# A change to a kernel

A Trainium2 kernel in raw Bass. Each change is traced through the code before it is run; then its result is given, and at the end why.

## The inputs

The reference program's inputs, by name, type and shape:

~~~text
x: float32 [32, 128, 128]
ctx_1024: float32 [32, 77, 128]
mask_BxS2_bk0: bool [32, 77]
L0_attn_w_qkv: float32 [384, 128]
L0_attn_w_out: float32 [128, 128]
L0_xattn_Wk: float32 [128, 128]
L0_xattn_Wv: float32 [128, 128]
L0_xattn_bv: float32 [128]
L0_xattn_Wq: float32 [128, 128]
L0_xattn_bq: float32 [128]
L0_xattn_Wo: float32 [128, 128]
L0_xattn_bo: float32 [128]
L0_ffn_router_kernel_DE: float32 [128, 8]
L0_ffn_kernel_gating_EDF: float32 [8, 128, 256]
L0_ffn_kernel_up_EDF: float32 [8, 128, 256]
L0_ffn_kernel_down_EFD: float32 [8, 256, 128]
L1_attn_P_q: float32 [16, 128, 64]
L1_attn_P_k: float32 [16, 128, 64]
L1_attn_P_v: float32 [16, 128, 64]
L1_attn_P_o: float32 [16, 128, 64]
L1_xattn_Wq: float32 [128, 128]
L1_xattn_bq: float32 [128]
L1_xattn_Wk: float32 [128, 128]
L1_xattn_bk: float32 [128]
L1_xattn_Wv: float32 [128, 128]
L1_xattn_bv: float32 [128]
L1_xattn_Wo: float32 [128, 128]
L1_xattn_bo: float32 [128]
L1_ffn_gate_w: float32 [128, 8]
L1_ffn_w1: float32 [8, 128, 512]
L1_ffn_b1: float32 [8, 512]
L1_ffn_w2: float32 [8, 512, 128]
L1_ffn_b2: float32 [8, 128]
L1_ffn_gamma: float32 [128]
L1_ffn_beta: float32 [128]
L2_attn_ln_g: float32 [128]
L2_attn_ln_b: float32 [128]
L2_attn_in_proj_w: float32 [512, 128]
L2_attn_conv_w: float32 [256, 1, 4]
L2_attn_conv_b: float32 [256]
L2_attn_x_proj_w: float32 [96, 256]
L2_attn_dt_proj_w: float32 [256, 64]
L2_attn_dt_proj_b: float32 [256]
L2_attn_A_log: float32 [256, 16]
L2_attn_D: float32 [256]
L2_attn_out_proj_w: float32 [128, 256]
L2_attn_dim_reduce_w: float32 [128, 256]
L2_attn_dim_reduce_b: float32 [128]
L2_attn_glu_w: float32 [256, 128]
L2_attn_glu_b: float32 [256]
L2_xattn_wq: float32 [128, 128]
L2_xattn_bq: float32 [128]
L2_xattn_wk: float32 [128, 128]
L2_xattn_bk: float32 [128]
L2_xattn_wv: float32 [128, 128]
L2_xattn_bv: float32 [128]
L2_xattn_wo: float32 [128, 128]
L2_xattn_bo: float32 [128]
L2_ffn_gate_w: float32 [128, 8]
L2_ffn_w0: float32 [128, 128]
L2_ffn_b0: float32 [128]
L2_ffn_w1: float32 [128, 128]
L2_ffn_b1: float32 [128]
L3_attn_Wq: float32 [128, 128]
L3_attn_bq: float32 [128]
L3_attn_Wk: float32 [128, 128]
L3_attn_bk: float32 [128]
L3_attn_Wv: float32 [128, 128]
L3_attn_bv: float32 [128]
L3_attn_Wo: float32 [128, 128]
L3_attn_bo: float32 [128]
L3_xattn_Wq: float32 [128, 128]
L3_xattn_Wkv: float32 [256, 128]
L3_xattn_Wout: float32 [128, 128]
L3_xattn_bout: float32 [128]
L3_ffn_w1: float32 [512, 128]
L3_ffn_conv_w: float32 [512, 1, 3]
L3_ffn_conv_b: float32 [512]
L3_ffn_w2: float32 [128, 512]
~~~

## The kernel

This version passes the check below. Parts that the changes do not touch are left out, as marked.

~~~python
from contextlib import ExitStack
import numpy as np
import concourse.bass as bass
from concourse import mybir
ALU = mybir.AluOpType
ACT = mybir.ActivationFunctionType
AX = mybir.AxisListType
F32 = mybir.dt.float32
BF16 = mybir.dt.bfloat16
U32 = mybir.dt.uint32
U8 = mybir.dt.uint8
B, T, D, C = 32, 128, 128, 77
NB = 4
STREAMS = 2
PASSES = B // (NB * STREAMS)
N = NB * T
NC_ = NB * C
H, DH = 16, 8
# ... lines 19 to 21 left out
DI, NS, DTR, DC = 256, 16, 64, 4
HID = 512
# ... lines 24 to 27 left out
PRE_D = 17
NESTED = ("L1f", "L2a")
LAST = 12
SCRATCH = 10304
ROWS = 128
USED = 72
# ... lines 34 to 49 left out
    half = DH // 2
# ... lines 51 to 54 left out
    return np.repeat(cos, H, axis=0), np.repeat(sin, H, axis=0)
def maximum_picker():
    out = np.zeros((128, H), np.float32)
    for part in range(3):
# ... lines 59 to 118 left out
    p["L3f"] = {"w1": w["L3_ffn_w1"].T, "conv": k_tiles(w["L3_ffn_conv_w"].reshape(HID, 3)),
                "convb": k_tiles(w["L3_ffn_conv_b"][:, None]), "w2": k_tiles(w["L3_ffn_w2"].T)}
# ... lines 121 to 133 left out
    def value(self, signal, name, i, ahead=0, by=1):
# ... lines 135 to 138 left out
SIGNALS = dict(
    mask="DVE: the masked keys' row of a stream",
    top="DVE: maxima of scores", top_p="Pool: a step of the maxima's parts", top_t="PE: transposed maxima",
# ... lines 142 to 148 stand in the diff
    scores="PE: scores", shift="DVE: a step of the softmax's shift", prob="ACT: exponentials",
    prob_d="DVE: masked products of the linear attention",
    turn="PE: transposed probabilities", turned="ACT: they are in SBUF", pv="PE: probabilities times values",
# ... lines 152 to 164 stand in the diff
    rb1="an odd pair of rows of B is on all partitions",
    wq="query parts are in DRAM", wk="key parts are in DRAM", wm="the masked keys' row is in DRAM",
    rq0="query stacks, heads 0 to 3", rq1="query stacks, heads 4 to 7",
# ... lines 168 to 173 left out
def declare(nc, ins, out, cols, rows, ctx):
    m = SharedNames()
    m.ins, m.out, m.cols, m.rows = ins, out, cols, rows
    def sb(name, shape, dt=F32):
        return ctx.enter_context(nc.sbuf_tensor("sb_" + name, shape, dt))
    m.W = {st: sb("weights_" + st, [128, width]) for st, (width, _) in cols.items()}
    m.brow3 = sb("bias_rows", [128, 128], BF16)
# ... lines 181 to 186 left out
    m.wsc = sb("wsc", [128, 8])
    m.carrier = sb("carrier", [128, 6])
    m.xin = [sb(f"xin{s}", [128, NB, D]) for s in range(STREAMS)]
    m.x = [sb(f"x{s}", [128, NB, D]) for s in range(STREAMS)]
    m.xn = [sb(f"xn{s}", [128, NB, D]) for s in range(STREAMS)]
    m.xT = [sb(f"xT{s}", [128, N]) for s in range(STREAMS)]
    m.ctxT = [sb(f"ctxT{s}", [128, NC_]) for s in range(STREAMS)]
    m.st = [sb(f"st{s}", [128, NB, 6]) for s in range(STREAMS)]
# ... lines 195 to 200 stand in the diff
    m.pick = sb("pick", [128, H], BF16)
    m.zerob = sb("zerob", [128, 128], BF16)
    m.topp = [sb(f"topp{s}", [128, ROWS], BF16) for s in range(STREAMS)]
    m.topT = [sb(f"topT{s}", [128, 2, T], BF16) for s in range(STREAMS)]
    def dram(name, n):
        return [nc.dram_tensor(f"{name}{s}", (ROWS, H, n), BF16, kind="Internal").ap() for s in range(STREAMS)]
    m.dq, m.dk = dram("query_parts", N), dram("key_parts", N)
    m.db = [nc.dram_tensor(f"state_rows{s}", [NS, N], F32, kind="Internal").ap() for s in range(STREAMS)]
    m.dkc, m.dkm = dram("context_key_parts", NC_), dram("masked_key_parts", NC_)
    m.bank = [[ctx.enter_context(nc.psum_tensor(f"bank{s}{k}", [128, 512], F32)) for k in range(4)]
              for s in range(STREAMS)]
    m.sem = [{name: ctx.enter_context(nc.semaphore(f"s_{name}{s}")) for name in [*SIGNALS, *LANDINGS]}
             for s in range(STREAMS)]
    m.s_w = {st: ctx.enter_context(nc.semaphore("s_w_" + st)) for st in cols}
    m.s_rows = ctx.enter_context(nc.semaphore("s_rows"))
    m.s_xin = [ctx.enter_context(nc.semaphore(f"s_xin{s}")) for s in range(STREAMS)]
    m.s_ctx = [ctx.enter_context(nc.semaphore(f"s_ctx{s}")) for s in range(STREAMS)]
    m.s_mask = [ctx.enter_context(nc.semaphore(f"s_mask_in{s}")) for s in range(STREAMS)]
    m.s_out = [ctx.enter_context(nc.semaphore(f"s_stored{s}")) for s in range(STREAMS)]
    m.s_pre_d = ctx.enter_context(nc.semaphore("s_pre_d"))
    m.s_pre_a = ctx.enter_context(nc.semaphore("s_pre_a"))
    m.s_pre_pe = ctx.enter_context(nc.semaphore("s_pre_pe"))
    m.s_pre_p = ctx.enter_context(nc.semaphore("s_pre_p"))
    m.s_fill = ctx.enter_context(nc.semaphore("s_fill"))
    return m
def cut(t, at, *shape):
    n = int(np.prod(shape))
    v = t[:, at:at + n]
    if len(shape) == 2:
        return v.rearrange("p (a b) -> p a b", b=shape[1])
    if len(shape) == 3:
        return v.rearrange("p (a b c) -> p a b c", b=shape[1], c=shape[2])
    return v
class Attention:
    def __init__(self, m, key):
        self.key, self.m = key, m
# ... lines 237 to 244 left out
        self.scale = float(self.dh) ** -0.5
# ... lines 246 to 250 left out
        self.early = [t for t, x in enumerate(self.tiles(0)) if self.ctx and x[0][0] in "kv"]
        tiles = self.tiles(0)
        self.main = [t for t in range(len(tiles)) if t not in self.early]
        self.before = 0.5 * len(self.main) + 1.2
    def time(self, tick):
        whole = self.before + self.period * self.blocks + 1
# ... lines 257 to 272 left out
    def w(self, name, lo=0, hi=None):
        at, width = self.col[name]
# ... lines 275 to 282 left out
        at = 8192 if self.wide else 4096
# ... lines 284 to 302 left out
    def tiles(self, block):
# ... lines 304 to 311 left out
        for n, dst in (("q", self.q), ("k", self.k)):
            bias = self.w(n + "b") if n + "b" in self.col else None
# ... lines 314 to 321 left out
        last = {}
# ... lines 323 to 339 left out
def attention_project_pe(pe, g, m, A, free, block, t):
# ... lines 341 to 343 left out
    bank = m.bank[s][k]
    g.wait_free(pe, free, s, k)
    src = m.ctxT[s] if kind[0] == "C" or (kind[0] == "V" and A.ctx) else m.xT[s]
# ... lines 347 to 356 left out
        last = pe.matmul(bank[:, 0:n], w, src[:, 0:n], start=True, stop=True)
    last.then_inc(*g.one("proj", (A.key, block, t)))
    free[s, k] = (A.taker(t, kind), (A.key, block, t))
# ... lines 360 to 365 left out
def attention_pe(pe, g, m, A, free):
# ... lines 367 to 375 left out
    def output(block):
# ... lines 377 to 389 left out
        free[s, 3] = ("x_upd", (A.key, block))
# ... lines 391 to 412 left out
        free[s, 2] = ("turned", (A.key, block, u))
# ... lines 414 to 423 left out
        free[s, 3] = ("norm", (A.key, block, u, "n"))
# ... lines 425 to 448 left out
def attention_project_act(act, g, m, A, block, t):
    s = g.s
    name, kind, _w, bias, dst = A.tiles(block)[t]
# ... lines 452 to 454 left out
    bank = m.bank[s][A.bank(t)]
# ... lines 456 to 459 left out
        for half in range(2):
# ... lines 461 to 484 left out
        act.activation(A.p(s, k), A.p(s, k), ACT.Exp, scale=A.scale)\
# ... lines 486 to 519 left out
        name, kind, _w, bias, dst = A.tiles(block)[t]
        me = (A.key, block, t)
        bank = m.bank[s][A.bank(t)]
# ... lines 523 to 602 left out
        self.key, self.m = key, m
# ... lines 604 to 610 left out
        self.scale = float(DH) ** -0.5
# ... lines 612 to 615 left out
        self.before = 7.0 if self.ctx else 10.0 if self.rotated else 9.0
        self.last = self.units + self.pv_lag + 2
        self.early = ["k", "v"] if self.ctx else []
        self.main = ["q"] if self.ctx else ["q", "qs", "k", "ks", "v"] if self.rotated else ["q", "k", "v"]
        self.bank = {}
# ... lines 621 to 654 left out
        at, width = self.col[name]
# ... lines 656 to 676 left out
        at = 8768 if name == "q" else 9536
        return cut(self.m.big[s], at, 768).bitcast(BF16)[:, 0:3 * n].rearrange("p (i n) -> p i n", n=n)
    def whole(self, s, name, k=0):
        return cut(self.m.big[s], (0 if name == "q" else 4096) + 512 * k, N if name == "q" else self.n)
# ... lines 681 to 698 left out
    bank = m.bank[s][k]
    src = m.ctxT[s] if A.ctx and name != "q" else m.xT[s]
# ... lines 701 to 708 left out
        free[s, k] = ("proj_a", (A.key, "v"))
    else:
        n = A.n if name[0] == "k" else N
        last = pe.matmul(bank[:, 0:n], A.w(name), src[:, 0:n], start=True, stop=True)
        free[s, k] = ("proj_d", (A.key, name, "turned" if A.rotated else "phi" if A.linear else "rest"))
# ... lines 714 to 732 left out
        bank = A.psum(s, ("scores", u))
# ... lines 734 to 750 left out
        bank = A.psum(s, ("shifted", u))
# ... lines 752 to 767 left out
        bank = m.bank[s][3]
# ... lines 769 to 776 left out
        free[s, 3] = ("heads", (A.key, u // 4))
# ... lines 778 to 784 left out
        free[s, k] = ("norm", (A.key, group, "n"))
# ... lines 786 to 792 left out
        free[s, k] = ("ctx_a", (A.key, 0, 0))
# ... lines 794 to 803 left out
        free[s, 3] = ("x_upd", (A.key, 0))
# ... lines 805 to 834 left out
    bank = m.bank[s][A.bank["v"]]
    act.activation(A.v(s)[:, :, :, 0:DH], bank[0:A.Tk, :].rearrange("p (b h d) -> p b h d", b=NB, d=DH), ACT.Copy)\
       .then_inc(*g.one("proj_a", (A.key, "v")))
def heads_high_act(act, g, m, A, name):
    s = g.s
    parts = A.parts(s, name)
    if A.linear or A.rotated:
# ... lines 842 to 845 left out
        ins = act.activation(parts[:, 0, :], A.whole(s, name), ACT.Copy)
    else:
        act.wait_ge(*g.at("proj", (A.key, name)))
        src = m.bank[s][A.bank[name]][:, 0:parts.shape[2]]
        if A.bias(name) is None:
            ins = act.activation(parts[:, 0, :], src, ACT.Copy)
        else:
            ins = act.activation(parts[:, 0, :], src, ACT.Identity, bias=A.bias(name))
# ... lines 854 to 867 left out
def heads_act(act, g, m, A):
# ... lines 869 to 879 left out
    def probabilities(u):
# ... lines 881 to 883 left out
        act.activation(A.pT(s, u).rearrange("p a b -> p (a b)"), A.psum(s, ("shifted", u))[0:A.Tk, :], ACT.Exp,
                       scale=A.scale).then_inc(*g.one("prob", (A.key, u)))
# ... lines 886 to 927 left out
def heads_rest_dve(dve, g, m, A, name):
    s = g.s
    parts = A.parts(s, name)
    dve.wait_ge(*g.at("proj_a", (A.key, name, "high")))
    if A.linear or A.rotated:
        ins = dve.tensor_tensor(A.whole(s, name), A.whole(s, name), parts[:, 0, :], ALU.subtract)
    else:
        src = m.bank[s][A.bank[name]][:, 0:parts.shape[2]]
        if A.bias(name) is None:
            ins = dve.tensor_tensor(A.whole(s, name), src, parts[:, 0, :], ALU.subtract)
        else:
            ins = dve.scalar_tensor_tensor(out=A.whole(s, name), in0=src, scalar=A.bias(name), in1=parts[:, 0, :],
# ... lines 940 to 943 left out
    parts = A.parts(s, name)
# ... lines 945 to 956 left out
def heads_dve(dve, g, m, A, base):
# ... lines 958 to 1003 left out
    def add():
        dve.wait_ge(*g.at("out", (A.key, 0)))
        src = m.x
        if base is m.xin:
            dve.wait_ge(*g.context_at())
            src = base
# ... lines 1010 to 1056 left out
        top, rest, parts, me = A.top(s, group), A.rest(s), m.topp[s], (A.key, group)
# ... lines 1058 to 1060 left out
        pool.tensor_tensor(parts[:, 0:H], top, m.const["ones"][:, 0:H], ALU.mult).then_inc(*g.one("top_p", me + ("high",)))
# ... lines 1062 to 1064 left out
        pool.tensor_tensor(parts[:, H:2 * H], rest, m.const["ones"][:, 0:H], ALU.mult).then_inc(*g.one("top_p", me + ("mid",)))
# ... lines 1066 to 1071 left out
    dst = A.dram(s, name)[0:USED].rearrange("(i j d) h n -> (d h) i j n", i=3, j=3)
# ... lines 1073 to 1105 left out
def norm_dve(dve, g, m, key, src, dst, made=None):
    s = g.s
    yield 0.0 if made is None else 0.02
    if made is not None:
        dve.wait_ge(*g.at("ln_xn", made))
# ... lines 1111 to 1115 left out
        last = dve.bn_stats(m.st[s][:, b, :], src[s][:, b, :])
# ... lines 1117 to 1120 left out
    for b in range(NB):
        last = dve.bn_aggr(m.mv[s][:, b, :], m.st[s][:, b, :])
    last.then_inc(*g.one("ln_aggr", key))
    yield 0.004 if made is None else 0.024
# ... lines 1125 to 1142 stand in the diff
    if key == "L3f":
        pe.wait_ge(*g.at("ff_d", "r3"))
    else:
        pe.wait_ge(*g.at("ln_xn", (key + "i" if key in NESTED else key)))
    g.wait_free(pe, free, s, 2)
    for b in range(NB):
        last = pe.transpose(m.bank[s][2][:, b * T:(b + 1) * T], src[s][:, b, :], m.const["ident"])
    last.then_inc(*g.one("ln_tr", key))
    free[s, 2] = ("ln_xT", key)
def turn_act(act, g, m, key, gain=None, shift=None):
# ... lines 1153 to 1155 left out
    if gain is None:
        act.activation(m.xT[s][:, :], m.bank[s][2][:, :], ACT.Copy).then_inc(*g.one("ln_xT", key))
# ... lines 1158 to 1160 left out
class Router:
    def __init__(self, m, key):
        self.m, self.key = m, key
        at = m.cols[key][1]["r"][0]
        self.w = m.W[key][:, at:at + E]
    def part(self, s, at, *shape):
        return cut(self.m.small[s], at, *shape)
# ... lines 1168 to 1175 left out
        last = pe.matmul(m.bank[s][3][:, E * b:E * b + E], m.xT[s][:, b * T:(b + 1) * T], R.w,
                         start=True, stop=True)
    last.then_inc(*g.one("rt_pe", R.key))
    free[s, 3] = ("rt_d", (R.key, "shift"))
# ... lines 1180 to 1224 left out
        last = dve.max(top(s)[:, b, :], p(s)[:, b, :])
# ... lines 1226 to 1230 left out
        last = dve.max_index(m.idx[s][:, b, :], top(s)[:, b, :], p(s)[:, b, :])
# ... lines 1232 to 1240 left out
        step("one", dve.tensor_scalar(a2(s), a1(s), 1.0, None, ALU.add))
# ... lines 1242 to 1283 left out
        self.m, self.key = m, key
# ... lines 1285 to 1289 left out
        at = self.col[name][0]
        return self.m.W[self.key][:, at + lo:at + hi]
    def h(self, s, e, f):
        return cut(self.m.big[s], 2048 * (e % 2) + 512 * f, N)
# ... lines 1294 to 1311 left out
        free[s, 0] = ("ff_a", (X.key, "cwT"))
# ... lines 1313 to 1319 left out
        free[s, 3] = ("dn_d", (X.key, "b2"))
# ... lines 1321 to 1409 left out
class Mamba:
    def __init__(self, m):
        self.m, self.key = m, "L2a"
        self.col = m.cols["L2a"][1]
    def w(self, name, lo=0, hi=None):
        at, width = self.col[name]
# ... lines 1416 to 1430 left out
    def y1(self, s):
        return cut(self.m.big[s], 5424, N)
    def h(self, s, k):
        return self.m.xn[s].rearrange("p b d -> p (b d)") if k == 3 else cut(self.m.big[s], 6448 + 512 * k, N)
    def rest(self, s):
        return cut(self.m.big[s], 5424, N)[0:96]
    def rows(self, s):
# ... lines 1438 to 1447 stand in the diff
        return self.h(s, 1)[0:DTR]
    def mo(self, s, way):
        return self.m.xT[s][:, :] if way == 0 else self.dl(s, 0)
    def at(self, way, part):
        return 0.06 + 0.45 * (way + part)
    def scan_at(self, way, n, part=0.0):
        return self.at(way, 0.15 + 0.8 * (n + part) / NS)
# ... lines 1455 to 1457 left out
def mamba_pe(pe, g, m, M, free):
    s = g.s
    for k in range(4):
        yield 0.05 + 0.001 * k
        pe.wait_ge(*g.at("ln_xT", "L2a"))
# ... lines 1463 to 1465 left out
        free[s, k] = ("mb_d", ("xi", k)) if k < 2 else ("mb_a", ("sz", k - 2))
    for way in range(2):
# ... lines 1468 to 1471 left out
        for half in range(2):
# ... lines 1473 to 1475 left out
        free[s, 0] = ("mb_d", ("rest", way))
        g.wait_free(pe, free, s, 1)
        for half in range(2):
# ... lines 1479 to 1481 left out
        free[s, 1] = ("mb_a", ("dtT", way))
        yield M.at(way, 0.05)
        pe.wait_ge(*g.at("mb_a", ("dtT", way)))
        for half in range(2):
# ... lines 1486 to 1490 left out
        def spread(n):
            row = n + NS
            if n == 0:
                pe.wait_ge(*g.at("mb_d", ("parts", way)))
# ... lines 1495 to 1501 stand in the diff
            yield M.scan_at(way, n, 0.6)
            pe.wait_ge(*g.at("sc_d", (way, n, "out", 0)))
# ... lines 1504 to 1510 left out
        free[s, 2] = ("mb_d", ("yd", way, 0))
        free[s, 3] = ("sc_d", (way, NS - 1, "scan", 1))
        yield M.at(way, 0.98)
        free[s, 0] = ("sc_d", (way, NS - 1, "scan", 0))
        g.wait_free(pe, free, s, 0)
        for half in range(2):
# ... lines 1517 to 1520 left out
        free[s, 0] = ("mb_a", ("mo", way))
# ... lines 1522 to 1524 left out
    for way in range(2):
        last = pe.matmul(m.bank[s][1][:, :], M.w("dim", 128 * way, 128 * way + 128), M.mo(s, way),
                         start=way == 0, stop=way == 1)
    last.then_inc(*g.one("mb_pe", "dim"))
    free[s, 1] = ("mb_a", "gelu")
    yield 0.975
    pe.wait_ge(*g.at("mb_a", "gelu"))
    row = m.rows["glu"]
    for pair in range(2):
        bank = m.bank[s][2 + pair]
# ... lines 1535 to 1544 left out
def mamba_act(act, g, m, M):
    s = g.s
    for half in range(2):
# ... lines 1548 to 1551 left out
    for way in range(2):
        for half in range(2):
# ... lines 1554 to 1558 left out
        act.activation(M.rows(s), m.bank[s][0][96:96 + NS, :], ACT.Copy).then_inc(*g.one("mb_a", ("rows", way)))
        act.wait_ge(*g.at("mb_pe", ("xdt", way)))
        act.activation(M.dtT(s), m.bank[s][1][0:DTR, :], ACT.Copy).then_inc(*g.one("mb_a", ("dtT", way)))
        for half in range(2):
# ... lines 1563 to 1566 left out
        for half in range(2):
# ... lines 1568 to 1571 left out
        for n in range(NS):
            for half in range(2):
# ... lines 1574 to 1577 left out
                else:
                    act.wait_ge(*g.at("sc_d", (way, n - 1, "scan", half)))
# ... lines 1580 to 1592 stand in the diff
    yield 0.967
    act.wait_ge(*g.at("mb_pe", "dim"))
    act.activation(M.u(s, 0), m.bank[s][1][:, :], ACT.Gelu, bias=M.w("dimb"))\
# ... lines 1596 to 1602 left out
def mamba_pool(pool, g, m, M):
    s = g.s
    yield 0.04
    for half in range(2):
        for at in (0, T + 3):
            last = pool.memset(M.xi(s, half)[:, :, at:at + 3], 0.0)
    last.then_inc(*g.one("proj_p", ("L2a", "pad")))
    for way in range(2):
        for n in range(NS):
            for half in range(2):
# ... lines 1613 to 1621 left out
                elif n >= 2:
                    pool.wait_ge(*g.at("sc_y1", (way, n - 2)))
                pool.tensor_tensor(M.h(s, 2 * (n % 2) + half), M.b_rows(s, n // 2)[:, n % 2, :], M.du(s, half), ALU.mult)\
                    .then_inc(*g.one("sc_in", (way, n, half)))
            if n >= 1:
                yield M.scan_at(way, n - 1, 1.2)
                mamba_sum(pool, g, M, way, n - 1)
        yield M.scan_at(way, NS - 1, 1.2)
# ... lines 1630 to 1645 stand in the diff
        yield M.at(way, 0.05)
        sp.wait_ge(*g.at("mb_a", ("rows", way)))
        sp.dma_start(m.db[s], M.rows(s)).then_inc(*g.landing("wb", way))
        for pair in range(NS // 2):
# ... lines 1650 to 1652 left out
            elif pair >= 2:
                yield M.scan_at(way, 2 * pair - 3, 0.1)
                sp.wait_ge(*g.at("sc_in", (way, 2 * pair - 3, 1)))
            sp.dma_start(M.b_rows(s, pair), m.db[s][None, 2 * pair:2 * pair + 2, :].to_broadcast([128, 2, N]))\
              .then_inc(*g.landing("rb%d" % (pair % 2), (way, pair)))
def mamba_dve(dve, g, m, M):
    s = g.s
    for half in range(2):
# ... lines 1661 to 1665 left out
    dve.wait_ge(*g.at("proj_p", ("L2a", "pad")))
    dve.tensor_tensor(m.x[s][:, :, :], m.x[s][:, :, :], m.xn[s][:, :, :], ALU.add)\
       .then_inc(*g.one("x_upd", ("L2a", "res")))
    for way in range(2):
        for j in range(DC):
            for half in range(2):
                yield M.at(way, 0.005 * j)
                at = j if way == 0 else 6 - j
                src = M.xi(s, half)[:, :, at:at + T]
                dst = M.timed(M.u(s, half), way)
                tap = M.w("conv", DC * half + j, DC * half + j + 1)
                if j == 0:
                    dve.wait_ge(*g.at("mb_d", ("xi", half)))
                    ins = dve.tensor_scalar(dst, src, tap, None, ALU.mult)
                else:
                    dve.wait_ge(*g.at("mb_d", ("conv", way, half, j - 1)))
                    ins = dve.scalar_tensor_tensor(out=dst, in0=src, scalar=tap, in1=dst,
# ... lines 1683 to 1727 left out
        for n in range(NS):
            for half in range(2):
                yield M.scan_at(way, n, 0.1 + 0.5 * half)
                if n == 0 and half == 0:
                    dve.wait_ge(*g.at("mb_d", ("parts", way)))
                    dve.memset(M.y1(s), 0.0).then_inc(*g.one("mb_d", ("clear", way)))
                dve.wait_ge(*g.at("sc_da", (way, n, half)))
                dve.wait_ge(*g.at("sc_in", (way, n, half)))
# ... lines 1736 to 1745 stand in the diff
        for half in range(2):
            yield M.at(way, 0.96)
            dve.wait_ge(*g.at("sc_in", (way, NS - 1, half)))
            dve.wait_ge(*g.at("sc_y" if half == 0 else "sc_y1", (way, NS - 1)))
            dve.scalar_tensor_tensor(out=M.timed(M.du(s, half), way),
# ... lines 1751 to 1753 left out
                                     op0=ALU.mult, op1=ALU.add).then_inc(*g.one("mb_d", ("yd", way, half)))
# ... lines 1755 to 1804 left out
class Quantised:
# ... lines 1806 to 1808 left out
    def w(self, name, lo=0, hi=None):
        at, width = self.col[name]
# ... lines 1811 to 1868 left out
def quantised_act(act, g, m, Q):
    s = g.s
    for j in range(4):
        yield 0.06 + 0.01 * j
        act.wait_ge(*g.at("ff_pe", ("h", j)))
        act.activation(Q.hp(s, j)[:, :, 1:T + 1], m.bank[s][j % 2][:, :].rearrange("p (b t) -> p b t", t=T),
                       ACT.Copy).then_inc(*g.one("ff_a", ("h", j)))
    for j in range(4):
        yield 0.16 + 0.06 * j
        act.wait_ge(*g.at("ff_d", ("conv", j, 2)))
        act.activation(Q.hs(s, j), Q.hs(s, j), ACT.Silu, bias=Q.w("convb", j, j + 1))\
           .then_inc(*g.one("ff_a", ("hs", j)))
    for b in range(NB):
        yield Q.time(b, 0.85)
        act.wait_ge(*g.at("ff_pe", ("back", b)))
        act.activation(Q.qT(s)[:, :, b * T:(b + 1) * T],
                       m.bank[s][2][:, :].bitcast(BF16)[:, 0:512].rearrange("p (j t) -> p j t", t=T),
                       ACT.Copy).then_inc(*g.one("ff_a", ("qT", b)))
def quantised_pool(pool, g, m, Q):
    s = g.s
    yield 0.04
# ... lines 1890 to 1896 stand in the diff
        last.then_inc(*g.one("ff_d", name))
    def after(name):
        dve.wait_ge(*g.at("ff_d", name))
    yield 0.02
    dve.wait_ge(*g.at("ln_xn", "L3f"))
# ... lines 1902 to 1931 left out
def quantised_dve(dve, g, m, Q):
    s = g.s
    for j in range(4):
        for tap in range(3):
            yield 0.12 + 0.06 * j + 0.01 * tap
# ... lines 1937 to 1943 stand in the diff
                ins = dve.scalar_tensor_tensor(out=Q.hs(s, j), in0=src, scalar=w, in1=Q.hs(s, j),
                                               op0=ALU.mult, op1=ALU.add)
            ins.then_inc(*g.one("ff_d", ("conv", j, tap)))
    for b in range(NB):
        def step(name, last):
            last.then_inc(*g.one("ff_d", (name, b)))
        def after(name):
            dve.wait_ge(*g.at("ff_d", (name, b)))
        yield Q.time(b, 0.0)
        dve.wait_ge(*g.at("ff_pe", ("tok", b)))
# ... lines 1954 to 1998 left out
    def start(self, i, ahead, before):
        self.i, self.ahead, self.before = i, ahead, before
        if before is None:
            self.made, self.free = {}, {}
    def at(self, signal, name):
        return self.m.sem[self.s][signal], self.numbers.value(signal, name, self.i, self.ahead)
    def one(self, signal, name):
        self.made[signal] = self.made.get(signal, 0) + 1
        self.numbers.count(signal, name, self.made[signal])
        return self.m.sem[self.s][signal], 1
# ... lines 2009 to 2021 left out
ORDER = ["L0a", "L0x", "L0f", "L1a", "L1x", "L1f", "L2a", "L2x", "L2f", "L3a", "L3x", "L3f"][:LAST]
# ... lines 2023 to 2027 left out
def in_turn(first, second):
    streams = [first, second]
    due = [next(st, None) for st in streams]
    while due != [None, None]:
        s = min((t, s) for s, t in enumerate(due) if t is not None)[1]
        due[s] = next(streams[s], None)
def last_step(m, key):
    if key in ("L0f", "L1f"):
        return "dn_d", (key, E - 1)
    if key == "L2f":
        return "dn_d", (key, 1)
    if key in ("L2a", "L3f"):
        return "x_upd", key
    return "x_upd", (key, 3 if key == "L1a" else 0)
def run_sublayers(engine, m, g, keys, i, ahead, sublayer, start=0.0):
# ... lines 2043 to 2075 stand in the diff
    A = {key: Attention(m, key) for key in ("L0x", "L1a")}
    S = {key: Heads(m, key) for key in HEADS}
    R = {key: Router(m, key) for key in ("L0f", "L1f", "L2f")}
    X = {key: Experts(m, key) for key in ("L0f", "L1f")}
    M = Mamba(m)
    Q = Quantised(m)
    at = m.cols["const"][1]
    m.const = {n: m.W["const"][:, a:a + width] for n, (a, width) in at.items()}
    inner = [t[:, :].rearrange("p (b d) -> p b d", d=D) for t in m.xT]
    quantised = [Q.xq(s) for s in range(STREAMS)]
    with nc.Block() as block:
        @block.tensor
        def _(pe):
            def sublayer(g, key):
                free = g.free
                pe.wait_ge(m.s_w[key], 16)
# ... lines 2092 to 2106 left out
                    yield from mamba_pe(pe, g, m, M, free)
                if key == "L2f":
                    yield from maps_pe(pe, g, m, free)
# ... lines 2110 to 2116 stand in the diff
                act.wait_ge(m.s_w[key], 16)
                if key in A:
# ... lines 2119 to 2125 stand in the diff
                    yield from turn_act(act, g, m, key)
                if key in A:
                    yield from attention_act(act, g, m, A[key])
# ... lines 2129 to 2135 left out
                    yield from mamba_act(act, g, m, M)
                if key == "L2f":
                    yield from maps_act(act, g, m)
# ... lines 2139 to 2145 stand in the diff
                dve.wait_ge(m.s_w[key], 16)
                base = m.xin if key == "L0a" else m.x
                if key in S:
# ... lines 2149 to 2163 left out
                    yield from mamba_dve(dve, g, m, M)
                if key == "L2f":
                    yield from maps_dve(dve, g, m)
# ... lines 2167 to 2173 stand in the diff
                yield from norm_pool(pool, g, m, key)
                if key in NESTED:
                    yield from norm_pool(pool, g, m, key + "i")
# ... lines 2177 to 2180 left out
                if key == "L2a":
                    yield from mamba_pool(pool, g, m, M)
# ... lines 2183 to 2189 stand in the diff
                lo = (i * STREAMS + s) * NB
                sp.dma_start(m.xin[s][:, :, :], m.ins["x"][lo:lo + NB].rearrange("b t d -> t b d"))\
                  .then_inc(m.s_xin[s], 16)
            def load_context(i, s):
# ... lines 2194 to 2209 stand in the diff
                    yield from heads_early_sp(sp, g, m, S[key])
                if key == "L0a" and number >= 1:
# ... lines 2212 to 2218 left out
                if key == "L0a" and number + 1 < PASSES:
                    yield 1.0
                    sp.wait_ge(*g.at("x_upd", ("L0a", 0)))
                    load_x(number + 1, s)
                if key == ORDER[-1]:
                    yield 1.0
                    lo = (number * STREAMS + s) * NB
# ... lines 2226 to 2233 stand in the diff
    with ExitStack() as ctx:
        m = declare(nc, ins, out, cols, rows, ctx)
        numbers = Numbers(known)
# ... lines 2237 to 2257 stand in the diff
    dve.tensor_tensor(m.sel3[0:32, :], ident[0:32, 0:32], ident[0:32, 32:64], ALU.add)
    dve.tensor_tensor(m.sel3[32:64, :], ident[32:64, 32:64], ident[32:64, 0:32], ALU.add)
    dve.tensor_tensor(m.sel3[64:96, :], ident[64:96, 64:96], ident[64:96, 0:32], ALU.add)
# ... lines 2261 to 2279 stand in the diff
    dve.wait_ge(m.s_pre_d, made + 2)
    made += 2
    for k in range(2):
        dve.tensor_scalar(w[k], w[k], m.wsc[:, 4 + k:5 + k], ROUND, ALU.mult, ALU.add).then_inc(m.s_pre_d, 1)
        dve.wait_ge(m.s_pre_d, made + 1)
        dve.tensor_scalar(w[k], w[k], ROUND, 1.0, ALU.subtract, ALU.min).then_inc(m.s_pre_d, 1)
        dve.wait_ge(m.s_pre_d, made + 2)
        if k == 0:
            dve.tensor_scalar(w[0], w[0], -1.0, m.wsc[:, 2:3], ALU.max, ALU.mult).then_inc(m.s_pre_d, 1)
# ... lines 2289 to 2328 stand in the diff
    w = {k: np.asarray(v) for k, v in inputs.items()}
    blocks = layouts(w)
# ... lines 2331 to 2350 left out
    for _ in range(2):
        nc = bacc.Bacc("TRN2", target_bir_lowering=False, num_devices=1)
        ins = {n: nc.dram_tensor(n, a.shape, U8 if n == "mask" else F32, kind="ExternalInput").ap()
# ... lines 2354 to 2358 left out
~~~

## The check

Each version is built for the chip and then run in the instruction-level simulator with its race detector on. The run must end, and the outputs must be finite and agree with the reference within bounds. A version can fail by a data race, a semaphore race, a deadlock, NaN or inf, wrong values, a read of memory that it has not written, or a refusal by the build. The simulator fills memory that was never written with NaN and refuses most reads of bytes that still belong to an earlier tile.

## Change 1, to the kernel above

~~~diff
--- before.py
+++ after.py
@@ -142,7 +142,8 @@
     top_a="ACT: they are in SBUF",
     heads="ACT: a group's unnormalised results are in SBUF", back="PE: they are transposed back",
     x_upd="DVE has updated the residual", ln_stat="DVE: statistics", ln_aggr="DVE: mean and variance",
-    ln_var="DVE: variance + eps", ln_rstd="Pool: reciprocal deviation", ln_xn="DVE: normalised tile",
+    ln_var="DVE: variance + eps", ln_rstd="Pool: reciprocal deviation",
+    ln_off="Pool: minus the mean in deviations", ln_xn="ACT: normalised tile",
     ln_tr="PE: transposed normalised tile", ln_xT="ACT: it is in SBUF",
     proj="PE: a projection is in PSUM", proj_a="ACT has taken a projection", proj_d="DVE has taken a projection",
     proj_p="Pool has finished a projection or cleared Mamba's edges",
@@ -152,13 +153,11 @@
     norm="DVE: a step of the normalisation", ctx_tr="PE: transposed heads", ctx_a="ACT: they are in SBUF",
     out="PE: output projection",
     rt_pe="PE: router", rt_d="DVE: router", rt_a="ACT: router",
-    ff_pe="PE: hidden tile or its parts", ff_a="ACT: hidden tile or its parts",
-    ff_d="DVE: hidden tile or its parts", dn_pe="PE: expert's output",
+    ff_pe="PE: hidden tile", ff_a="ACT: hidden tile", ff_d="DVE: hidden tile", dn_pe="PE: expert's output",
     dn_d="DVE: expert's output added",
     mb_pe="PE: Mamba", mb_a="ACT: Mamba", mb_d="DVE: Mamba",
     sc_bc="PE: a row of C on all partitions", sc_da="ACT: decay", sc_d="DVE: scan", sc_y="PE: state added to y",
-    sc_in="Pool: a state's input", sc_c="ACT: a row of C is in SBUF", sc_out="Pool: state times C",
-    sc_y1="Pool: state added to the second half's y",
+    sc_in="Pool: a state's input", sc_y1="Pool: state added to the second half's y",
 )
 LANDINGS = dict(
     wb="rows of B are in DRAM", rb0="an even pair of rows of B is on all partitions",
@@ -195,6 +194,8 @@
     m.mv = [sb(f"mv{s}", [128, NB, 2]) for s in range(STREAMS)]
     m.ve = [sb(f"ve{s}", [128, NB]) for s in range(STREAMS)]
     m.rs = [sb(f"rs{s}", [128, NB]) for s in range(STREAMS)]
+    m.nm = [sb(f"nm{s}", [128, NB]) for s in range(STREAMS)]
+    m.minus = sb("minus", [128, NB])
     m.small = [sb(f"small{s}", [128, 256]) for s in range(STREAMS)]
     m.idx = [sb(f"idx{s}", [128, NB, 8], U32) for s in range(STREAMS)]
     m.big = [sb(f"big{s}", [128, SCRATCH]) for s in range(STREAMS)]
@@ -1125,18 +1126,25 @@
     dve.wait_ge(*g.at("ln_aggr", key))
     dve.tensor_scalar(m.ve[s][:, :], m.mv[s][:, :, 1], EPS, None, ALU.add)\
        .then_inc(*g.one("ln_var", key))
-    yield 0.01 if made is None else 0.03
-    dve.wait_ge(*g.at("ln_rstd", key))
-    for b in range(NB):
-        last = dve.tensor_scalar(dst[s][:, b, :], src[s][:, b, :], m.mv[s][:, b, 0:1], m.rs[s][:, b:b + 1],
-                                 ALU.subtract, ALU.mult)
-    last.then_inc(*g.one("ln_xn", key))
 def norm_pool(pool, g, m, key):
     s = g.s
     yield 0.03 if key in (k + "i" for k in NESTED) else 0.01
+    pool.wait_ge(*g.at("ln_aggr", key))
+    pool.tensor_tensor(m.nm[s][:, :], m.mv[s][:, :, 0], m.minus[:, :], ALU.mult)
     pool.wait_ge(*g.at("ln_var", key))
     pool.tensor_tensor(m.rs[s][:, :], m.ve[s][:, :], m.const["neghalf"], ALU.pow)\
         .then_inc(*g.one("ln_rstd", key))
+    pool.wait_ge(*g.at("ln_rstd", key))
+    pool.tensor_tensor(m.nm[s][:, :], m.nm[s][:, :], m.rs[s][:, :], ALU.mult)\
+        .then_inc(*g.one("ln_off", key))
+def norm_act(act, g, m, key, src, dst, made=None):
+    s = g.s
+    yield 0.01 if made is None else 0.03
+    act.wait_ge(*g.at("ln_off", key))
+    for b in range(NB):
+        last = act.activation(dst[s][:, b, :], src[s][:, b, :], ACT.Identity, bias=m.nm[s][:, b:b + 1],
+                              scale=m.rs[s][:, b:b + 1])
+    last.then_inc(*g.one("ln_xn", key))
 def turn_pe(pe, g, m, key, src, free):
     s = g.s
     yield 0.04
@@ -1438,10 +1446,6 @@
         return self.h(s, 2)[96:96 + NS]
     def b_rows(self, s, pair):
         return cut(self.m.big[s], 8192 + 1024 * (pair % 2), 2, N)
-    def c_row(self, s):
-        return cut(self.m.big[s], 5936, N)
-    def on_pool(self, n):
-        return n % 2 != 1
     def mid(self, s):
         return cut(self.m.big[s], 5936, 256).bitcast(BF16)[0:96]
     def dtT(self, s):
@@ -1495,7 +1499,7 @@
             g.wait_free(pe, free, s, 1)
             pe.matmul(m.bank[s][1][:, :], m.sel3[0:96, row:row + 1].to_broadcast([96, 128]), M.parts(s),
                       start=True, stop=True).then_inc(*g.one("sc_bc", (way, n)))
-            free[s, 1] = ("sc_d", (way, n, "out", 0 if M.on_pool(n) else 1))
+            free[s, 1] = ("sc_d", (way, n, "out", 1))
         yield M.at(way, 0.13)
         spread(0)
         for n in range(NS):
@@ -1580,13 +1584,6 @@
                 act.activation(M.dA(s, half), M.dl(s, half), ACT.Exp,
                                scale=m.Aneg[:, NS * half + n:NS * half + n + 1])\
                    .then_inc(*g.one("sc_da", (way, n, half)))
-            if M.on_pool(n):
-                yield M.at(way, 0.135) if n == 0 else M.scan_at(way, n - 1, 1.15)
-                act.wait_ge(*g.at("sc_bc", (way, n)))
-                last = [k for k in range(n) if M.on_pool(k)][-1:]
-                if last:
-                    act.wait_ge(*g.at("sc_out", (way, last[0])))
-                act.activation(M.c_row(s), m.bank[s][1][:, :], ACT.Copy).then_inc(*g.one("sc_c", (way, n)))
         yield M.at(way, 0.99)
         act.wait_ge(*g.at("mb_pe", ("out", way)))
         act.activation(M.mo(s, way), m.bank[s][0][:, :], ACT.Copy).then_inc(*g.one("mb_a", ("mo", way)))
@@ -1630,16 +1627,9 @@
         mamba_sum(pool, g, M, way, NS - 1)
 def mamba_sum(pool, g, M, way, n):
     s = g.s
-    h = M.h(s, 2 * (n % 2) + 1)
-    if M.on_pool(n):
-        pool.wait_ge(*g.at("sc_c", (way, n)))
-        pool.wait_ge(*g.at("sc_d", (way, n, "scan", 1)))
-        pool.tensor_tensor(h, M.c_row(s), h, ALU.mult).then_inc(*g.one("sc_out", (way, n)))
-        pool.wait_ge(*g.at("sc_out", (way, n)))
-    else:
-        pool.wait_ge(*g.at("sc_d", (way, n, "out", 1)))
+    pool.wait_ge(*g.at("sc_d", (way, n, "out", 1)))
     pool.wait_ge(*g.at("mb_d", ("clear", way)) if n == 0 else g.at("sc_y1", (way, n - 1)))
-    pool.tensor_tensor(M.y1(s), M.y1(s), h, ALU.add).then_inc(*g.one("sc_y1", (way, n)))
+    pool.tensor_tensor(M.y1(s), M.y1(s), M.h(s, 2 * (n % 2) + 1), ALU.add).then_inc(*g.one("sc_y1", (way, n)))
 def mamba_sp(sp, g, m, M):
     s = g.s
     for way in range(2):
@@ -1736,10 +1726,8 @@
                 h = M.h(s, 2 * (n % 2) + half)
                 dve.tensor_tensor_scan(h, M.dA(s, half), h, 0.0, ALU.mult, ALU.add)\
                    .then_inc(*g.one("sc_d", (way, n, "scan", half)))
-                if half == 1 and M.on_pool(n):
-                    continue
                 yield M.scan_at(way, n, 0.35 + 0.5 * half)
-                dve.wait_ge(*(g.at("sc_c", (way, n)) if M.on_pool(n) else g.at("sc_bc", (way, n))))
+                dve.wait_ge(*g.at("sc_bc", (way, n)))
                 dve.wait_ge(*g.at("sc_d", (way, n, "scan", half)))
                 dve.tensor_tensor(h, m.bank[s][1][:, :], h, ALU.mult)\
                    .then_inc(*g.one("sc_d", (way, n, "out", half)))
@@ -1890,7 +1878,7 @@
     for j in range(4):
         for at in (0, T + 1):
             last = pool.memset(Q.hp(s, j)[:, :, at:at + 1], 0.0)
-    last.then_inc(*g.one("proj_p", ("L3f", "pad")))
+    last.then_inc(*g.one("proj_p", "pad"))
 def quantise_tokens_dve(dve, g, m, Q):
     s = g.s
     def step(name, last):
@@ -1937,7 +1925,7 @@
             src, w = Q.hp(s, j)[:, :, tap:tap + T], Q.w("conv", 3 * j + tap, 3 * j + tap + 1)
             if tap == 0:
                 dve.wait_ge(*g.at("ff_a", ("h", j)))
-                dve.wait_ge(*g.at("proj_p", ("L3f", "pad")))
+                dve.wait_ge(*g.at("proj_p", "pad"))
                 ins = dve.tensor_scalar(Q.hs(s, j), src, w, None, ALU.mult)
             else:
                 dve.wait_ge(*g.at("ff_d", ("conv", j, tap - 1)))
@@ -2043,33 +2031,24 @@
     now = start
     for key in keys:
         n = ORDER.index(key)
-        own = i
-        if not isinstance(i, int):
-            reg = engine.alloc_register()
-            engine.reg_mov(reg, i)
-            own = engine.snap(reg, min_val=0, max_val=PASSES - 2)
-        g.start(own, ahead, last_step(m, ORDER[n - 1]) if n else None)
+        g.start(i, ahead, last_step(m, ORDER[n - 1]) if n else None)
         for t in sublayer(g, key):
             now = max(now, start + (NORM_SPAN * t / 0.05 if t < 0.05 else
                                     NORM_SPAN + (SPAN[key] - NORM_SPAN) * (t - 0.05) / 0.95))
             yield now
         start += SPAN[key]
-def run_passes(engine, m, numbers, sublayer, unrolled=None):
+def run_passes(engine, m, numbers, sublayer, later):
     g = [Gauge(m, numbers, s) for s in range(STREAMS)]
     early, late = (ORDER[:CUT0], ORDER[CUT0:]), (ORDER[:CUT1], ORDER[CUT1:])
     def part(first, second, lead=0.0):
         in_turn(run_sublayers(engine, m, g[0], *first, sublayer, lead),
                 run_sublayers(engine, m, g[1], *second, sublayer))
-    part((early[0], 0, 0), ([], 0, 0))
+    in_turn(run_sublayers(engine, m, g[0], early[0], 0, 0, sublayer), later)
     def whole(i):
         part((early[1], i, 0), (late[0], i, 0), LEAD)
         part((early[0], i, 1), (late[1], i, 0))
-    if unrolled is not None:
-        for i in unrolled(PASSES - 1):
-            whole(i)
-    else:
-        with engine.Fori(0, PASSES - 1) as i:
-            whole(i)
+    for i in range(PASSES - 1):
+        whole(i)
     part((early[1], PASSES - 1, 0), (late[0], PASSES - 1, 0), LEAD)
     part(([], 0, 0), (late[1], PASSES - 1, 0))
 def write_program(nc, m, numbers):
@@ -2110,7 +2089,7 @@
                 if key == "L3f":
                     yield from quantised_pe(pe, g, m, Q, free)
             setup_pe(pe, m)
-            run_passes(pe, m, numbers, sublayer)
+            run_passes(pe, m, numbers, sublayer, later_pe(pe, m))
         @block.scalar
         def _(act):
             def sublayer(g, key):
@@ -2119,7 +2098,9 @@
                     yield from attention_early_act(act, g, m, A[key])
                 if key in S:
                     yield from heads_early_act(act, g, m, S[key])
+                yield from norm_act(act, g, m, key, m.xin if key == "L0a" else m.x, m.xn)
                 if key in NESTED:
+                    yield from norm_act(act, g, m, key + "i", m.xn, inner, made=key)
                     gain, shift = (m.W[key][:, a:a + 1] for a, _ in (m.cols[key][1]["g"], m.cols[key][1]["b"]))
                     yield from turn_act(act, g, m, key, gain, shift)
                 else:
@@ -2139,7 +2120,7 @@
                 if key == "L3f":
                     yield from quantised_act(act, g, m, Q)
             setup_act(act, m)
-            run_passes(act, m, numbers, sublayer)
+            run_passes(act, m, numbers, sublayer, later_act(act, m))
         @block.vector
         def _(dve):
             def sublayer(g, key):
@@ -2167,7 +2148,7 @@
                 if key == "L3f":
                     yield from quantised_dve(dve, g, m, Q)
             setup_dve(dve, m)
-            run_passes(dve, m, numbers, sublayer)
+            run_passes(dve, m, numbers, sublayer, later_dve(dve, m))
         @block.gpsimd
         def _(pool):
             def sublayer(g, key):
@@ -2183,7 +2164,7 @@
                 if key == "L3f":
                     yield from quantised_pool(pool, g, m, Q)
             setup_pool(pool, m)
-            run_passes(pool, m, numbers, sublayer)
+            run_passes(pool, m, numbers, sublayer, later_pool(pool, m))
         @block.sync
         def _(sp):
             def load_x(i, s):
@@ -2194,16 +2175,28 @@
                 lo = (i * STREAMS + s) * NB
                 sp.dma_start(m.ctxT[s][:, :], m.ins["ctxT"][:, lo * C:(lo + NB) * C]).then_inc(m.s_ctx[s], 16)
                 sp.dma_start(m.mask8[:, s, :], m.ins["mask"][:, lo * C:(lo + NB) * C]).then_inc(m.s_mask[s], 16)
-            sp.dma_start(m.W["const"][:, :], m.ins["w_const"]).then_inc(m.s_w["const"], 16)
+            def load_weights(key):
+                sp.dma_start(m.W[key][:, :], m.ins["w_" + key]).then_inc(m.s_w[key], 16)
+            def later_sp():
+                yield 45.0
+                load_weights("L0x")
+                load_weights("L0f")
+                load_weights("L1a")
+                load_weights("L1x")
+                load_weights("L3f")
+                fill_rest(sp, m)
+                for key in ("L2a", "L1f", "L2x", "L2f", "L3a", "L3x"):
+                    load_weights(key)
+                load_x(0, 1)
+                load_context(0, 1)
+                yield 300.0
+                sp.wait_ge(m.s_fill, 16 * FILLS)
+            load_weights("const")
+            load_x(0, 0)
+            load_weights("L0a")
             sp.dma_start(raw_bias_rows(m), m.ins["rows"]).then_inc(m.s_rows, 16)
-            for key in ("L3f", "L0a", "L2a"):
-                if key == "L0a":
-                    for s in range(STREAMS):
-                        load_x(0, s)
-                        load_context(0, s)
-                sp.dma_start(m.W[key][:, :], m.ins["w_" + key]).then_inc(m.s_w[key], 16)
-            for key in [key for key in m.W if key not in ("const", "L3f", "L0a", "L2a")]:
-                sp.dma_start(m.W[key][:, :], m.ins["w_" + key]).then_inc(m.s_w[key], 16)
+            load_context(0, 0)
+            fill_first(sp, m)
             def sublayer(g, key):
                 s, number = g.s, g.i + g.ahead
                 if key in S:
@@ -2226,8 +2219,7 @@
                     sp.wait_ge(*g.at(*last_step(m, key)))
                     sp.dma_start(m.out[lo:lo + NB].rearrange("b t d -> t b d"), m.x[s][:, :, :])\
                       .then_inc(m.s_out[s], 16)
-            setup_sp(sp, m)
-            run_passes(sp, m, numbers, sublayer, range)
+            run_passes(sp, m, numbers, sublayer, later_sp())
             for s in range(STREAMS):
                 sp.wait_ge(m.s_out[s], 16 * PASSES)
 def build(nc, ins, out, cols, rows, known):
@@ -2237,21 +2229,33 @@
         write_program(nc, m, numbers)
     return numbers.known
 def raw_bias_rows(m):
-    return cut(m.big[1], 0, 128)[0:96]
+    return cut(m.big[1], 8192, 128)[0:96]
+def zeros(m, width):
+    return cut(m.big[1], 0, H * width // 2).bitcast(BF16)[0:ROWS - USED].rearrange("p (h n) -> p h n", h=H)
+def ones_row(m):
+    return cut(m.big[1], 4096, H * N // 2).bitcast(BF16)[0:1].rearrange("p (h n) -> p h n", h=H)
 def setup_pe(pe, m):
     pe.wait_ge(m.s_w["const"], 16)
     pe.wait_ge(m.s_pre_d, 5)
-    pe.matmul(m.bank[0][0][:, 0:2], m.const["ones"], m.wsc[:, 0:2], start=True, stop=True).then_inc(m.s_pre_pe, 1)
+    pe.wait_ge(m.s_pre_p, 2)
+def later_pe(pe, m):
+    yield 200.0
+    pe.wait_ge(m.s_pre_d, 9)
+    pe.matmul(m.bank[1][0][:, 0:2], m.const["ones"], m.wsc[:, 0:2], start=True, stop=True).then_inc(m.s_pre_pe, 1)
+    yield 300.0
     pe.wait_ge(m.s_pre_d, PRE_D)
-    pe.wait_ge(m.s_pre_p, 3)
 def setup_act(act, m):
     act.wait_ge(m.s_w["const"], 16)
+    act.activation(ones_row(m), m.const["ones"][0:1, 0:1, None].to_broadcast([1, H, N]), ACT.Copy)\
+       .then_inc(m.s_pre_a, 1)
+def later_act(act, m):
+    yield 250.0
     act.wait_ge(m.s_w["L2a"], 16)
     at = m.cols["L2a"][1]["alog"][0]
     act.activation(m.Aneg[:, :], m.W["L2a"][:, at:at + 2 * NS], ACT.Exp).then_inc(m.s_pre_a, 1)
-    act.wait_ge(m.s_pre_a, 1)
+    act.wait_ge(m.s_pre_a, 2)
     act.activation(m.Aneg[:, :], m.Aneg[:, :], ACT.Copy, scale=-1.0).then_inc(m.s_pre_a, 1)
-    act.wait_ge(m.s_pre_a, 2)
+    act.wait_ge(m.s_pre_a, 3)
 def setup_dve(dve, m):
     dve.wait_ge(m.s_w["const"], 16)
     ident = m.const["ident"]
@@ -2261,19 +2265,33 @@
     dve.tensor_copy(m.causalb[:, :], m.const["causal"])
     dve.tensor_copy(m.pick[:, :], m.const["pick"])
     dve.tensor_copy(m.identb[:, :], ident).then_inc(m.s_pre_d, 1)
+    raw, parts = raw_bias_rows(m), m.brow3
+    mid = cut(m.big[1], 8320, 64).bitcast(BF16)[0:96]
+    dve.wait_ge(m.s_rows, 16)
+    dve.tensor_copy(parts[0:96, :], raw).then_inc(m.s_pre_d, 1)
+    dve.wait_ge(m.s_pre_d, 2)
+    dve.tensor_tensor(raw, raw, parts[0:96, :], ALU.subtract).then_inc(m.s_pre_d, 1)
+    dve.wait_ge(m.s_pre_d, 3)
+    dve.tensor_copy(mid, raw).then_inc(m.s_pre_d, 1)
+    dve.wait_ge(m.s_pre_d, 4)
+    dve.tensor_copy(parts[32:64, :], mid[32:64])
+    dve.tensor_tensor(parts[64:96, :], raw[64:96], mid[64:96], ALU.subtract).then_inc(m.s_pre_d, 1)
+def later_dve(dve, m):
+    yield 200.0
     dve.wait_ge(m.s_w["L3f"], 16)
     col = m.cols["L3f"][1]
     w = [m.W["L3f"][:, col[n][0]:col[n][0] + HID] for n in ("w1", "w2")]
-    made = 1
+    made = 5
     for k in range(2):
-        t = cut(m.big[0], 512 * k, HID)
+        t = cut(m.big[1], 8448 + 512 * k, HID)
         dve.scalar_tensor_tensor(out=t, in0=w[k], scalar=-1.0, in1=w[k], op0=ALU.mult, op1=ALU.max)\
            .then_inc(m.s_pre_d, 1)
         dve.wait_ge(m.s_pre_d, made + 1)
         dve.tensor_reduce(m.wsc[:, k:k + 1], t, AX.X, ALU.add).then_inc(m.s_pre_d, 1)
         made += 2
+    yield 220.0
     dve.wait_ge(m.s_pre_pe, 1)
-    dve.tensor_scalar(m.wsc[:, 2:4], m.bank[0][0][:, 0:2], 1.0 / (D * HID), 1e-5, ALU.mult, ALU.max)\
+    dve.tensor_scalar(m.wsc[:, 2:4], m.bank[1][0][:, 0:2], 1.0 / (D * HID), 1e-5, ALU.mult, ALU.max)\
        .then_inc(m.s_pre_d, 1)
     dve.wait_ge(m.s_pre_d, made + 1)
     dve.reciprocal(m.wsc[:, 4:6], m.wsc[:, 2:4]).then_inc(m.s_pre_d, 1)
@@ -2289,40 +2307,31 @@
         else:
             dve.tensor_scalar(m.w2t[:, :], w[1], -1.0, None, ALU.max).then_inc(m.s_pre_d, 1)
         made += 3
-    raw, parts = raw_bias_rows(m), m.brow3
-    mid = cut(m.big[1], 128, 64).bitcast(BF16)[0:96]
-    dve.wait_ge(m.s_rows, 16)
-    dve.tensor_copy(parts[0:96, :], raw).then_inc(m.s_pre_d, 1)
-    dve.wait_ge(m.s_pre_d, made + 1)
-    dve.tensor_tensor(raw, raw, parts[0:96, :], ALU.subtract).then_inc(m.s_pre_d, 1)
-    dve.wait_ge(m.s_pre_d, made + 2)
-    dve.tensor_copy(mid, raw).then_inc(m.s_pre_d, 1)
-    dve.wait_ge(m.s_pre_d, made + 3)
-    dve.tensor_copy(parts[32:64, :], mid[32:64])
-    dve.tensor_tensor(parts[64:96, :], raw[64:96], mid[64:96], ALU.subtract).then_inc(m.s_pre_d, 1)
-    assert made + 4 == PRE_D
-def filler(m, name):
-    return cut(m.big[1], 2048 if name == "q" else 2304, 256).bitcast(BF16)[0:ROWS - USED]
-def setup_sp(sp, m):
-    sp.wait_ge(m.s_pre_p, 3)
-    n = 0
-    for s in range(STREAMS):
-        for dst, name in ((m.dq[s], "q"), (m.dk[s], "k"), (m.dkc[s], "k"), (m.dkm[s], "k")):
-            width = dst.shape[2]
-            src = filler(m, name)[:, None, 0:width].to_broadcast([ROWS - USED, H, width])
-            sp.dma_start(dst[USED:ROWS], src).then_inc(m.s_fill, 16)
-            n += 16
-    sp.wait_ge(m.s_fill, n)
+    assert made == PRE_D
+FILLS = 10
+def fill_first(sp, m):
+    sp.wait_ge(m.s_pre_p, 1)
+    sp.dma_start(m.dk[0][USED:ROWS], zeros(m, N)).then_inc(m.s_fill, 16)
+    sp.dma_start(m.dq[0][USED + 1:ROWS], zeros(m, N)[1:]).then_inc(m.s_fill, 16)
+    sp.wait_ge(m.s_pre_a, 1)
+    sp.dma_start(m.dq[0][USED:USED + 1], ones_row(m)).then_inc(m.s_fill, 16)
+    sp.wait_ge(m.s_fill, 48)
+def fill_rest(sp, m):
+    for dst in (m.dkm[0], m.dkc[0], m.dk[1], m.dkm[1], m.dkc[1]):
+        sp.dma_start(dst[USED:ROWS], zeros(m, dst.shape[2])).then_inc(m.s_fill, 16)
+    sp.dma_start(m.dq[1][USED + 1:ROWS], zeros(m, N)[1:]).then_inc(m.s_fill, 16)
+    sp.dma_start(m.dq[1][USED:USED + 1], ones_row(m)).then_inc(m.s_fill, 16)
 def setup_pool(pool, m):
     pool.wait_ge(m.s_w["const"], 16)
-    pool.memset(filler(m, "k"), 0.0)
-    pool.memset(filler(m, "q"), 0.0).then_inc(m.s_pre_p, 1)
-    pool.wait_ge(m.s_pre_p, 1)
-    pool.memset(filler(m, "q")[0:1], 1.0).then_inc(m.s_pre_p, 1)
+    pool.memset(cut(m.big[1], 0, 4096)[0:ROWS - USED], 0.0).then_inc(m.s_pre_p, 1)
     pool.memset(m.zerob[:, :], 0.0)
+    pool.memset(m.minus[:, :], -1.0)
     for s in range(STREAMS):
         last = pool.memset(m.topp[s][:, :], 0.0)
     last.then_inc(m.s_pre_p, 1)
+def later_pool(pool, m):
+    yield 50.0
+    pool.wait_ge(m.s_pre_p, 2)
 def kernel(**inputs):
     import concourse.bacc as bacc
     from concourse.bass_utils import run_bass_kernel_spmd
~~~

### Trace

1. The diff, hunk by hunk.
   - `SIGNALS`: adds `ln_off`; removes `sc_c` and `sc_out`; `ln_xn` moves to ACT.
   - `declare`: adds `m.nm[s]` and `m.minus`, 16 bytes per partition each.
   - Norm: the DVE apply is removed, Pool computes `nm`, and `norm_act` writes `xn` or `xT`.
   - Mamba: removes `c_row` and `on_pool`; DVE multiplies both halves from bank 1, and Pool only sums.
   - Pad signal: renamed to `"pad"` on both sides.
   - `run_passes`: `Fori` is unrolled, and the first part interleaves a `later` generator.
   - SP: weights and fills are split into early and late, with `FILLS = 10`.
   - Setup: raw bias moves to `big[1]` 8192, zeros to 0, ones to 4096, L3f scratch to 8448, the weight-scale product to `bank[1][0]`, and `s_pre_*` counts are renumbered.

2. `s_pre_d` counts. `setup_dve` makes 1 for the constants, then 2, 3, 4, 5 for the bias parts. `later_dve` has `made = 5`; two trips give 9, which meets PE's `wait_ge(m.s_pre_d, 9)`. Scale and reciprocal give 11, and two trips of 3 give 17 = `PRE_D`. These counts close.

3. Can the late parts deadlock? SP loads L3f at 45 with no wait before it in `later_sp`. DVE emits its four increments at 200, PE answers with `s_pre_pe`, and DVE waits for that at 220. PE waits for `PRE_D` at 300. The late steps do not wait backwards, so no cycle appears among them.

4. `s_pre_a`: the ones row makes 1, `Exp` makes 2 and is awaited, the sign makes 3 and is awaited. SP waits for 1 before sending the ones row. Closed.

5. Fills. `fill_first` sends 3 DMAs and waits for 48, the full sum with no later increment in flight. `fill_rest` sends 5 + 2 = 7, and 10 × 16 = 160 matches the wait at 300. Zeros need 16·512/2 = 4096 words, exactly 0..4096. Rows 72..127 number 56, and `zeros(m, N)[1:]` gives 55 rows for 73..127. Ones occupy 4096..8192, raw 8192..8320, mid 8320..8384, and L3f scratch 8448..9472, below 10304. All are disjoint.

6. Can stream 1 overwrite `big[1]` while fills still read it? `later` drains before the first `whole`, and SP has waited for 160 by then. Whether every other engine meets a later SP landing before writing `big[1]` depends on waits in lines that are left out. That point stays open.

7. `bank[1][0]`: PE writes, DVE reads after `s_pre_pe`, and PE then waits for `PRE_D`, which follows the DVE read. Stream 1 starts after the first `in_turn` ends. Closed.

8. Mamba. For n = 0, 1 and 15, DVE waits for `sc_bc` and the scan, then writes `h` with `("out", half)`. The bank is freed by `(n, "out", 1)`, now made for every n. DVE's half 1 product is later in its queue than half 0's. Pool waits for `("out", 1)` and for the previous `sc_y1`. No printed line still names `sc_c` or `sc_out`. Only the second half's `h` goes to Pool.

9. `norm_act` operands: `nm` and `rs` are `[128, 1]` columns in SBUF, legal as bias and scale. ACT waits for `ln_off`, made by the product that reads `rs` after `wait_ge(ln_rstd)`, so both are complete. `x` is ordered through `ln_aggr`. In the nested case DVE waits for `ln_xn` of `made` before new statistics, so neither `mv`, `rs` nor `nm` is replaced while ACT reads. The L2a residual read of `xn` follows that same DVE wait. Closed.

10. Inside `norm_pool`, the first write of `nm` has no increment. Its reader follows `pool.wait_ge(*g.at("ln_rstd", key))`, made by a later Pool instruction. By the Trainium skill on GPSIMD, each core takes the next instruction after its share of the current one, and completion needs all eight cores. Completion of the `rs` instruction therefore covers the earlier `nm` write.

11. `m.minus` is the other input of that first product. Its writer is `pool.memset(m.minus[:, :], -1.0)` in `setup_pool`, without an increment. The following `last.then_inc(m.s_pre_p, 1)` covers it at value 2. Does Pool wait for 2 before reading? `setup_pool` ends without a wait. The only Pool wait for 2 is in `later_pool`, after `yield 50.0`.

12. Order of emission by `in_turn`: the first `next` of stream 0 stops at norm_pool's `yield 0.01`, time `NORM_SPAN * 0.2`. `later_pool` stops at 50. The smaller time goes first, so unless `NORM_SPAN` exceeds 250 the L0a norm is emitted before the wait. `later_sp` reserves only 45 before loading L0x's weights, so a norm of 250 is implausible. In the Pool sublayer, `norm_pool` is the first statement.

13. Does `pool.wait_ge(*g.at("ln_aggr", key))` bring the order indirectly? DVE's setup waits for `s_w["const"]` and `s_rows`; its sublayer waits for `s_w["L0a"]` and the input. SP issues all of these before `fill_first`, whose wait is only for `s_pre_p` 1, the zeros before `minus`. PE does wait for 2, but the printed statistics do not pass through PE. A few DVE lines of the L0a norm are left out; on the printed lines no increment after the `minus` memset reaches Pool before the read.

14. Does program order on Pool suffice? The skill says consecutive Pool instructions do not wait for each other across cores. Here memset and product both use all 128 partitions, so each core reads what it wrote, and stale data on the chip is not expected. Is a race detector satisfied by that? The kernel orders same-partition Pool pairs explicitly: `sc_y1` before the next sum, `ln_rstd` before the product, and formerly `s_pre_p` 1 between two memsets of the filler. ACT likewise waits for its own `s_pre_a`, long before `Aneg` is used. That points to a check that wants a semaphore for same-engine pairs, and `minus` lacks one. The two `topp` memsets between add distance but no wait.

15. `topp` has the same question: Pool's WAW on it follows DVE maxima, which need PE's scores, and PE waited for `s_pre_p` 2. That one closes through PE. It confirms that `minus` is the exception, because it is read before PE takes any part.

16. Ranking: the `minus` memset and the L0a product in `norm_pool` are unordered by any printed wait, at the very first norm. The `big[1]` handover comes later and is undecided. Values would probably be right, so the expected failure is the detector's report of a write and a read of `sb_minus`. The doubt is whether the detector accepts Pool's program order here.

Verdict before the run: it fails with a data race (chance of passing: 30 in 100).

### Result

The version failed with a data race.

~~~text
RaceCondition: Single-core race (core 0)
READ(sb_minus) without proper synchronization with prior op WRITE(sb_minus) which is Pool instruction #7, but this READ is only synchronized with Pool instructions through #4.
Prior Instruction I-45640 :  PL Memset out=[dt.float32@sb_minus_set:[[4, 128], [1, 4]]] mode=Const constant=3212836864 
Current Instruction I-45644 :  PL TensorTensor wait:S[s_ln_aggr0]>=1 out=[dt.float32@sb_nm0_set:[[4, 128], [1, 4]]] in=[dt.float32@sb_mv0_set:[[8, 128], [2, 4]], dt.float32@sb_minus_set:[[4, 128], [1, 4]]] op=AluOpType.mult 
~~~

## Trying a fix

Step 11 found it: Pool memset #7 writes `sb_minus`; the L0a product, behind only `ln_aggr0` >= 1, is synchronized through #4. A repair can make Pool wait for `s_pre_p` 2 in `setup_pool`, ahead of every norm; `later_pool` keeps only its delay.

~~~diff
--- before.py
+++ after.py
@@ -2330,4 +2330,5 @@
         last = pool.memset(m.topp[s][:, :], 0.0)
     last.then_inc(m.s_pre_p, 1)
+    pool.wait_ge(m.s_pre_p, 2)
 def later_pool(pool, m):
     yield 50.0
~~~

The last `topp` memset brings `s_pre_p` to 2 after the `minus` memset, and Pool now waits for that before any sublayer. Both increments are Pool's own and precede the wait, so no count changes and no deadlock arises. The remaining risk is a fault hidden so far, chiefly stream 1 writing `big[1]` while the late fills read the zeros and ones there; that depends on left-out lines. The fix itself looks sound. Chance of passing: 77 in 100.

The patched version passed the check.

The run confirms that the wait in `setup_pool` orders the pair; the patched version was not run on a chip. It makes the order that the detector found missing; Pool also waits for the `zerob` and `topp` memsets. "`later_pool` keeps only its delay" is false: its `pool.wait_ge(m.s_pre_p, 2)` stays, now redundant. Waiting for 2 in `norm_pool` before the first product would also do. The feared `big[1]` race, partly a guess at left-out lines, did not show.

## Why change 1 failed

The deciding rule, which the message bears out: an earlier Pool write counts as ordered before a later Pool read only through a wait that covers it or an explicit drain. Before the change the pair did not exist: DVE took the mean straight from `m.mv`, and on the printed lines Pool read no constant that it had written itself.

On a chip, memset and product both start at partition 0 and span 128 partitions, so each core reads what it wrote itself. The skill's stale read needs a different core, so this looks like the checker's objection only; not run on a chip.

The trace in hindsight. Steps 11 to 14 decided it. Step 13, "whose wait is only for `s_pre_p` 1": `fill_first` also waits for `s_pre_a` 1 and `s_fill` 48. Steps 1 and 8, "Pool only sums" and "Only the second half's `h` goes to Pool": Pool also writes both halves of `h` under `sc_in`. Step 12 guessed at `NORM_SPAN`, which is left out; the message confirms the order it inferred. Step 13's finding that nothing orders the pair indirectly rested partly on left-out DVE lines, and the message agrees with it. The doubt in step 14 is settled: the detector does not accept Pool's program order.

To carry over. When a setup constant gains a reader on the engine that writes it, check that a semaphore wait covering the write or an explicit drain is emitted before the first read, and check separately whether the same Q7 cores do both.
